# A change to a kernel

A Trainium2 kernel in raw Bass. Each change is traced through the code before it is run; then its result is given, and at the end why.

## The inputs

From the reference program:

~~~python
kernel_name = 'mk_seq_preln_d4_jaxref_r8_6b16f7'
~~~

The reference program's inputs, by name, type and shape:

~~~text
L0_attn_x: float32 [8, 512, 128]
L0_attn_Wq: float32 [128, 128]
L0_attn_Wk: float32 [128, 64]
L0_attn_Wv: float32 [128, 64]
L0_attn_memory: float32 [64, 64]
L0_attn_memory_norm: float32 [64]
L0_attn_memory_weight: float32 [1]
L0_ffn_gate_v: float32 [8, 128]
L0_ffn_gate_g: float32 [8]
L0_ffn_gate_b: float32 [8]
L0_ffn_w1_v: float32 [8, 512, 128]
L0_ffn_w1_g: float32 [8, 512]
L0_ffn_b1: float32 [8, 512]
L0_ffn_w2_v: float32 [8, 128, 512]
L0_ffn_w2_g: float32 [8, 128]
L0_ffn_b2: float32 [8, 128]
L1_attn_qK: float32 [128, 128]
L1_attn_qV: float32 [128, 128]
L1_attn_kK: float32 [128, 128]
L1_attn_kV: float32 [128, 128]
L1_attn_vK: float32 [128, 128]
L1_attn_vV: float32 [128, 128]
L1_attn_pK: float32 [128, 128]
L1_attn_pV: float32 [128, 128]
L1_attn_fK: float32 [512, 128]
L1_attn_fV: float32 [512, 128]
L1_ffn_Wg: float32 [128, 6]
L1_ffn_bg: float32 [6]
L1_ffn_W1: float32 [6, 128, 256]
L1_ffn_b1: float32 [6, 256]
L1_ffn_W2: float32 [6, 256, 128]
L1_ffn_b2: float32 [6, 128]
L2_attn_fw_in_w: float32 [512, 128]
L2_attn_fw_conv_w: float32 [256, 1, 4]
L2_attn_fw_conv_b: float32 [256]
L2_attn_fw_xproj_w: float32 [40, 256]
L2_attn_fw_dt_w: float32 [256, 8]
L2_attn_fw_dt_b: float32 [256]
L2_attn_fw_Alog: float32 [256, 16]
L2_attn_fw_Dp: float32 [256]
L2_attn_fw_out_w: float32 [128, 256]
L2_attn_bw_in_w: float32 [512, 128]
L2_attn_bw_conv_w: float32 [256, 1, 4]
L2_attn_bw_conv_b: float32 [256]
L2_attn_bw_xproj_w: float32 [40, 256]
L2_attn_bw_dt_w: float32 [256, 8]
L2_attn_bw_dt_b: float32 [256]
L2_attn_bw_Alog: float32 [256, 16]
L2_attn_bw_Dp: float32 [256]
L2_attn_bw_out_w: float32 [128, 256]
L2_attn_proj_w: float32 [128, 256]
L2_attn_proj_b: float32 [128]
L2_attn_ln_w: float32 [128]
L2_attn_ln_b: float32 [128]
L2_ffn_gate_W: float32 [128, 8]
L2_ffn_W1: float32 [8, 128, 64]
L2_ffn_b1: float32 [8, 64]
L2_ffn_W2: float32 [8, 64, 128]
L2_ffn_b2: float32 [8, 128]
L2_ffn_Ws1: float32 [128, 64]
L2_ffn_bs1: float32 [64]
L2_ffn_Ws2: float32 [64, 128]
L2_ffn_bs2: float32 [128]
L2_ffn_route_scale: float32 []
L3_attn_Wq: float32 [128, 128]
L3_attn_Wk: float32 [128, 128]
L3_attn_Wv: float32 [128, 128]
L3_ffn_gate_w: float32 [16, 128]
L3_ffn_expert_bias: float32 [16]
L3_ffn_w_gate: float32 [16, 128, 128]
L3_ffn_w_up: float32 [16, 128, 128]
L3_ffn_w_down: float32 [16, 128, 128]
L3_ffn_shared_gate_w: float32 [128, 128]
L3_ffn_shared_up_w: float32 [128, 128]
L3_ffn_shared_down_w: float32 [128, 128]
~~~

## The kernel

This version passes the check below. Parts that the changes do not touch are left out, as marked.

~~~python
from contextlib import ExitStack
import concourse.bass as bass
from concourse import mybir
F32 = mybir.dt.float32
BF16 = mybir.dt.bfloat16
ALU = mybir.AluOpType
ACT = mybir.ActivationFunctionType
AX = mybir.AxisListType
P = 128
NB = 8
L = 512
T = NB * L
NT = T // P
TC = L // P
D = 128
# ... lines 16 to 20 left out
def chunk(c):
    return bass.ds(c * L, L)
# ... lines 23 to 31 left out
def stage_setup(nc, S, inp, fs):
    pending, clears = S.pending, S.clears
    S.pending, S.clears, S.n_cleared = [], [], len(clears)
    with nc.Block() as block:
# ... lines 36 to 44 left out
        def _(dve):
# ... lines 46 to 51 left out
            for sem, count in S.setup_primes + [p for f in fs.values() for p in f.primes]:
# ... lines 53 to 73 left out
def layer_norm(nc, S, src, dst, aside=None, affine=None):
# ... lines 75 to 77 left out
    S.pending, S.clears, S.primes = [], [], []
# ... lines 79 to 81 left out
    shifted = S.sem(f"ln_shifted{call}") if affine is not None else None
    with ExitStack() as ctx:
        def sb(name, shape, dt=F32):
            return ctx.enter_context(nc.sbuf_tensor(f"ln_{name}{call}", shape, dt))
        sq = [sb(f"sq{k}", [P, L]) for k in range(2)]
        parts, rows = sb("parts", [P, 96], BF16), sb("rows", [96, P], BF16)
        rest, std, v, rstd = (sb(n, [P, NT]) for n in ("rest", "std", "v", "rstd"))
        ring = ctx.enter_context(nc.psum_tensor(f"ln_ring{call}", [P, 4, L], F32))
        var = ctx.enter_context(nc.psum_tensor(f"ln_var{call}", [P, NT], F32))
        turned = ctx.enter_context(nc.psum_tensor(f"ln_turned{call}", [96, P], F32))
# ... lines 92 to 100 left out
        def _(pe):
            def means(c):
                pe.wait_ge(S.ln_centered, base + c + 1)
                nc.tensor.matmul(ring[:, c % 4, :], S.mean_w[:, :], src[:, chunk(c)],
# ... lines 105 to 121 left out
            nc.tensor.matmul(turned[:, :], parts[:, :], S.ident_b[:, :], start=True, stop=True).then_inc(S.ln_turned, 1)
# ... lines 123 to 131 left out
        def _(dve):
            for sem, count in primes:
                dve.sem_inc(sem, count)
            for c in range(NB):
                dve.wait_ge(S.ln_mean, base + c + 1)
                nc.vector.tensor_tensor(dst[:, chunk(c)], src[:, chunk(c)], ring[:, c % 4, :],
                                        ALU.subtract).then_inc(S.ln_centered, 1)
                if aside is not None:
# ... lines 140 to 142 left out
            nc.vector.tensor_scalar(v[:, :], var[:, :], EPS, None, ALU.add)
# ... lines 144 to 146 left out
            chain(nc.vector.tensor_scalar(v[:, :], v[:, :], -0.5, 1.5, ALU.mult, ALU.add))
            chain(nc.vector.tensor_tensor(rstd[:, :], rstd[:, :], v[:, :], ALU.mult))
            chain(nc.vector.tensor_copy(parts[:, 0:NT], rstd[:, :]))
            chain(nc.vector.tensor_tensor(rest[:, :], rstd[:, :], parts[:, 0:NT], ALU.subtract))
            nc.vector.tensor_copy(parts[:, SELW:SELW + NT], rest[:, :]).then_inc(S.ln_split, 1)
            dve.wait_ge(S.ln_split, call + 1)
            nc.vector.tensor_tensor(parts[:, 2 * SELW:2 * SELW + NT], rest[:, :], parts[:, SELW:SELW + NT],
                                    ALU.subtract).then_inc(S.ln_rstd, 1)
            dve.wait_ge(S.ln_turned, call + 1)
            nc.vector.tensor_copy(rows[:, :], turned[:, :]).then_inc(S.ln_rows, 1)
            def add_shifted(c):
                dve.wait_ge(shifted, c + 1)
                nc.vector.tensor_tensor(S.x[:, chunk(c)], S.x[:, chunk(c)], dst[:, chunk(c)], ALU.add)
            for c in range(NB):
                dve.wait_ge(S.ln_spread, base + c + 1)
                nc.vector.tensor_tensor(dst[:, chunk(c)], dst[:, chunk(c)], ring[:, c % 4, :],
                                        ALU.mult).then_inc(S.ln_normed, 1)
                if affine is not None and c >= 2:
                    add_shifted(c - 2)
            if affine is not None:
                add_shifted(NB - 2)
                add_shifted(NB - 1)
            if aside is not None:
                aside.vector(dve, NB)
        @block.scalar
        def _(act):
            for c in range(NB):
                act.wait_ge(S.ln_centered, base + c + 5)
                act.wait_ge(S.ln_var, base + c + 1)
                nc.scalar.activation(sq[c % 2][:, :], dst[:, chunk(c)], ACT.Square).then_inc(S.ln_squared, 1)
            act.wait_ge(S.ln_var, base + NB + 2)
            nc.scalar.activation(std[:, :], var[:, :], ACT.Sqrt, bias=S.eps[:, 0:1]).then_inc(S.ln_std, 1)
            if aside is not None:
                aside.scalar(act)
            if affine is not None:
                gain, offset = affine
                for c in range(NB):
                    act.wait_ge(S.ln_normed, base + c + 5)
                    nc.scalar.activation(dst[:, chunk(c)], dst[:, chunk(c)], ACT.Identity, bias=offset, scale=gain
                                         ).then_inc(shifted, 1)
        @block.gpsimd
        def _(pool):
# ... lines 189 to 192 left out
            if aside is not None:
                aside.gpsimd(pool)
def layer_norm_twice(nc, S, src, once, twice):
# ... lines 196 to 198 left out
    S.pending, S.primes = [], []
    clears, S.clears = S.clears, []
# ... lines 201 to 204 left out
    with ExitStack() as ctx:
        def sb(name, shape, dt=F32):
            return ctx.enter_context(nc.sbuf_tensor(f"ln2_{name}{call}", shape, dt))
# ... lines 208 to 210 left out
        rest = sb("rest", [P, 2, NT])
        std, v, rstd = sb("std", [P, 2, NT]), sb("v", [P, 2, NT]), sb("rstd", [P, 2, NT])
        ring = ctx.enter_context(nc.psum_tensor(f"ln2_ring{call}", [P, 4, L], F32))
        var = ctx.enter_context(nc.psum_tensor(f"ln2_var{call}", [P, NT], F32))
        turned = ctx.enter_context(nc.psum_tensor(f"ln2_turned{call}", [96, 2, P], F32))
# ... lines 216 to 224 left out
        def _(pe):
            def means(c):
                pe.wait_ge(S.ln_centered, base + c + 1)
                nc.tensor.matmul(ring[:, c % 4, :], S.mean_w[:, :], src[:, chunk(c)],
# ... lines 229 to 245 left out
            for j in range(2):
                last = nc.tensor.matmul(turned[:, j, :], parts[:, j, :], S.ident_b[:, :], start=True, stop=True)
# ... lines 248 to 259 left out
        def _(dve):
# ... lines 261 to 263 left out
            for c in range(NB):
                dve.wait_ge(S.ln_mean, base + c + 1)
                nc.vector.tensor_tensor(once[:, chunk(c)], src[:, chunk(c)], ring[:, c % 4, :],
# ... lines 267 to 269 left out
            nc.vector.tensor_scalar(v[:, 0, :], var[:, :], EPS, None, ALU.add)
            nc.vector.tensor_scalar(v[:, 1, :], var[:, :], 1.0 + EPS, EPS * EPS, ALU.mult, ALU.add)
# ... lines 272 to 274 left out
            chain(nc.vector.tensor_scalar(v[:, :, :], v[:, :, :], -0.5, 1.5, ALU.mult, ALU.add))
            chain(nc.vector.tensor_tensor(rstd[:, :, :], rstd[:, :, :], v[:, :, :], ALU.mult))
            chain(nc.vector.tensor_copy(parts[:, :, 0:NT], rstd[:, :, :]))
            chain(nc.vector.tensor_tensor(rest[:, :, :], rstd[:, :, :], parts[:, :, 0:NT], ALU.subtract))
            nc.vector.tensor_copy(parts[:, :, SELW:SELW + NT], rest[:, :, :]).then_inc(S.ln_split, 1)
            dve.wait_ge(S.ln_split, call + 1)
            nc.vector.tensor_tensor(parts[:, :, 2 * SELW:2 * SELW + NT], rest[:, :, :], parts[:, :, SELW:SELW + NT],
                                    ALU.subtract).then_inc(S.ln_rstd, 1)
            dve.wait_ge(S.ln_turned, call + 1)
            nc.vector.tensor_copy(rows[:, :, :], turned[:, :, :]).then_inc(S.ln_rows, 1)
            for c in range(NB):
                dve.wait_ge(S.ln_spread, base + c + 1)
                nc.vector.tensor_tensor(twice[:, chunk(c)], once[:, chunk(c)], ring[:, 2 * (c % 2) + 1, :], ALU.mult)
                nc.vector.tensor_tensor(once[:, chunk(c)], once[:, chunk(c)], ring[:, 2 * (c % 2), :],
                                        ALU.mult).then_inc(S.ln_normed, 1)
        @block.scalar
        def _(act):
            for c in range(NB):
                act.wait_ge(S.ln_centered, base + c + 5)
                act.wait_ge(S.ln_var, base + c + 1)
                nc.scalar.activation(sq[c % 2][:, :], once[:, chunk(c)], ACT.Square).then_inc(S.ln_squared, 1)
# ... lines 296 to 304 left out
def mixture(nc, S, f):
    E, EG, K, kind = f.E, f.EG, f.K, f.kind
    U, R, LAG = len(f.units), 4, 2
    gated = f.units[0].up is not None
# ... lines 309 to 316 left out
    HN, QN = NT // 2, NT // 4
    RANKS = E + 13
    PER = -(-RANKS // U)
    TURN_AT = LAG + 1
# ... lines 321 to 323 left out
    S.pending, S.clears, S.primes = [], [], []
# ... lines 325 to 328 left out
    with ExitStack() as ctx:
        def sb(name, shape, dt=F32):
            return ctx.enter_context(nc.sbuf_tensor(f"{f.name}_{name}", shape, dt))
        def ps(name, shape):
            return ctx.enter_context(nc.psum_tensor(f"{f.name}_{name}", shape, F32))
        gates_b = sb("gates_b", [96, T], BF16)
        gates_f = sb("gates_f", [96, T]) if f.b2 is not None else None
        sq = [sb(f"sq{k}", [P, L]) for k in range(2)]
        root_parts, root_rows = sb("root_parts", [P, 96], BF16), sb("root_rows", [96, P], BF16)
        root_rest = sb("root_rest", [P, NT])
        std, v, rstd = sb("std", [P, NT]), sb("v", [P, NT]), sb("rstd", [P, NT])
        lg, score, key = sb("lg", [P, NT, E]), sb("score", [P, NT, E]), sb("key", [P, NT, E])
        beats = sb("beats", [P, NT, E, E], BF16)
        rank, picked = sb("rank", [P, NT, E]), sb("picked", [P, NT, E])
        top, total = sb("top", [P, NT]), sb("total", [P, NT])
        gate, rest = sb("gate", [P, NT, EG]), sb("rest", [P, NT, EG])
        parts = sb("parts", [P, NT, 96], BF16)
        a, s = sb("a", [P, R, L]), sb("s", [P, R, L])
        m = sb("m", [P, R, L]) if gated else None
        hid = ps("hid", [P, 4, L])
        spread = ps("spread", [P, 2, L])
        y = ps("y", [P, L])
        turned = ps("turned", [96, TC, P])
        ring = hid
        var, root_turned = spread[:, 0, 0:NT], spread[0:96, 0, P:2 * P]
# ... lines 354 to 373 left out
        def _(pe):
            def means(c):
                pe.wait_ge(S.ln_centered, base + c + 1)
                nc.tensor.matmul(ring[:, c % 4, :], S.mean_w[:, :], S.x[:, chunk(c)],
# ... lines 378 to 394 left out
            def turn(c):
# ... lines 396 to 398 left out
                for t in range(TC):
                    last = nc.tensor.matmul(turned[:, t, :], parts[:, c * TC + t, :], S.ident_b[:, :],
# ... lines 401 to 430 left out
            for n in range(NB * U + LAG):
                if n < NB * U:
# ... lines 433 to 438 left out
                    if gated:
                        nc.tensor.matmul(hid[:, 2 * (n % 2), :], unit.w1, h[:, chunk(c)], start=True, stop=True)
                        nc.tensor.matmul(hid[:, 2 * (n % 2) + 1, :], unit.up, h[:, chunk(c)], start=True, stop=True
                                         ).then_inc(f.hidden, 1)
                    else:
                        nc.tensor.matmul(hid[:, n % 4, :], unit.w1, h[:, chunk(c)], start=True, stop=True
                                         ).then_inc(f.hidden, 1)
                if n >= LAG:
                    c, u = divmod(n - LAG, U)
# ... lines 448 to 451 left out
                    pe.wait_ge(f.scaled, n - LAG + 1)
                    nc.tensor.matmul(y[:, :], f.units[u].w2, s[:, (n - LAG) % R, :], start=(u == 0),
                                     stop=(u == U - 1 and f.b2 is None)).then_inc(f.used, 1)
                    if u == U - 1 and f.b2 is not None:
                        pe.wait_ge(f.turned_copied_f, c + 1)
                        nc.tensor.matmul(y[:, :], f.b2, gates_f[:, chunk(c)], start=False,
                                         stop=True).then_inc(f.summed, 1)
                if n < NB * U:
                    c, u = divmod(n, U)
                    g = group_of[u]
                    if groups[g][0] == u:
# ... lines 463 to 470 left out
                        nc.tensor.matmul(spread[:, k % 2, :], f.units[u].gate, gates_b[:, chunk(c)],
# ... lines 472 to 475 left out
        def _(act):
# ... lines 477 to 483 left out
            def copy_gates(c):
                act.wait_ge(f.turned_done, c + 1)
                nc.scalar.activation(gates_b[:, chunk(c)], turned[:, :, :].rearrange("p t n -> p (t n)"),
                                     ACT.Copy).then_inc(f.turned_copied, 1)
            for c in range(NB):
                act.wait_ge(S.ln_centered, base + c + 5)
                act.wait_ge(S.ln_var, base + c + 1)
                nc.scalar.activation(sq[c % 2][:, :], h[:, chunk(c)], ACT.Square).then_inc(S.ln_squared, 1)
# ... lines 492 to 496 left out
            for n in range(NB * U):
# ... lines 498 to 503 left out
                nc.scalar.activation(a[:, n % R, :], hid[:, slot, :], f.func,
                                     bias=unit.bias if unit.bias is not None else 0.0,
                                     scale=unit.scale if unit.scale is not None else 1.0).then_inc(f.activated, 1)
# ... lines 507 to 509 left out
        def _(pool):
# ... lines 511 to 516 left out
            if f.b2 is not None:
                for c in range(NB):
                    pool.wait_ge(f.turned_copied, c + 1)
                    nc.gpsimd.tensor_copy(gates_f[:, chunk(c)], gates_b[:, chunk(c)]).then_inc(f.turned_copied_f, 1)
        @block.vector
        def _(dve):
            step = Chain(dve, f.step, f.prep_steps)
            def normalise(c):
                dve.wait_ge(f.logits_done, c + 1)
                dve.wait_ge(S.ln_spread, base + c + 1)
                nc.vector.tensor_tensor(h[:, chunk(c)], h[:, chunk(c)], ring[:, c % 4, :],
                                        ALU.mult).then_inc(S.ln_normed, 1)
            def take_logits(n):
# ... lines 530 to 532 left out
                if kind in ("mask", "softmax"):
                    dve.wait_ge(f.logits_read, n + 1)
                    step(nc.vector.tensor_tensor(key[:, half(n), :], lg[:, half(n), :], rows(f.router_bias, HN), ALU.add))
# ... lines 536 to 539 left out
            def rank_step(n, k):
                t = quarter(n)
                if k == 0:
# ... lines 543 to 545 left out
                    elif kind == "sigmoid_bias":
                        dve.wait_ge(f.score_done, n // 2 + 1)
                        step(nc.vector.tensor_tensor(key[:, t, :], score[:, t, :], rows(f.router_bias, QN), ALU.add))
# ... lines 549 to 557 left out
                elif k == E + 1:
                    step(nc.vector.tensor_reduce(rank[:, t, :], beats[:, t, :, :], AX.X, ALU.add))
# ... lines 560 to 562 left out
                elif k <= E + 8:
# ... lines 564 to 570 left out
                    elif k == E + 5:
                        step(nc.vector.tensor_reduce(total[:, t], picked[:, t, :], AX.X, ALU.add))
# ... lines 573 to 587 left out
            def scale(n):
# ... lines 589 to 599 left out
                if u == 0 and c >= 1:
                    add(c - 1)
            def add(c):
                if f.b2 is not None:
                    dve.wait_ge(f.summed, c + 1)
                else:
                    dve.wait_ge(f.used, U * c + U)
                nc.vector.tensor_tensor(S.x[:, chunk(c)], S.x[:, chunk(c)], y[:, :], ALU.add).then_inc(f.added, 1)
            for sem, count in primes:
                dve.sem_inc(sem, count)
            for c in range(NB):
                dve.wait_ge(S.ln_mean, base + c + 1)
                nc.vector.tensor_tensor(h[:, chunk(c)], S.x[:, chunk(c)], ring[:, c % 4, :],
# ... lines 613 to 615 left out
            nc.vector.tensor_scalar(v[:, :], var, EPS, None, ALU.add)
# ... lines 617 to 619 left out
            chain(nc.vector.tensor_scalar(v[:, :], v[:, :], -0.5, 1.5, ALU.mult, ALU.add))
            chain(nc.vector.tensor_tensor(rstd[:, :], rstd[:, :], v[:, :], ALU.mult))
            chain(nc.vector.tensor_copy(root_parts[:, 0:NT], rstd[:, :]))
            chain(nc.vector.tensor_tensor(root_rest[:, :], rstd[:, :], root_parts[:, 0:NT], ALU.subtract))
            nc.vector.tensor_copy(root_parts[:, SELW:SELW + NT], root_rest[:, :]).then_inc(S.ln_split, 1)
            dve.wait_ge(S.ln_split, call + 1)
            nc.vector.tensor_tensor(root_parts[:, 2 * SELW:2 * SELW + NT], root_rest[:, :],
                                    root_parts[:, SELW:SELW + NT], ALU.subtract).then_inc(S.ln_rstd, 1)
# ... lines 628 to 652 left out
            add(NB - 1)
# ... lines 654 to 696 left out
    S.at = s
    S.setup_primes += [(s.maxed, 3), (s.exp_done, 2), (s.pv_done, 2), (s.evacuated, 2)]
def attend(nc, S, a):
# ... lines 700 to 702 left out
    with ExitStack() as ctx:
        def sb(name, shape, dt=F32):
            return ctx.enter_context(nc.sbuf_tensor(f"{a.name}_{name}", shape, dt))
        def ps(name, shape):
            return ctx.enter_context(nc.psum_tensor(f"{a.name}_{name}", shape, F32))
# ... lines 708 to 720 left out
        st = ps("st", [P, 2, 2 * L])
        sc = ps("sc", [P, 3, L])
        pv = ps("pv", [P, L])
# ... lines 724 to 749 left out
        def _(sp):
            def load(b, g, k, first=False):
# ... lines 752 to 759 left out
                for i in range(3):
                    r = 3 * DH * i
                    sp.dma_start(q[k][r:r + 3 * DH, 4 * g:4 * g + 4, :],
                                 a.q_rows[4 * g:4 * g + 4, :, chunk(b)].rearrange("h r n -> r h n")
                                 ).then_inc(s.stack[k][g], 16)
                    for j in range(3):
                        sp.dma_start(kk[k][r + DH * j:r + DH * j + DH, n * g:n * g + n, :],
                                     a.k_rows[n * g:n * g + n, DH * i:DH * i + DH, chunk(b)].rearrange("h r n -> r h n")
# ... lines 768 to 773 left out
            def load_v(b, k, first=False):
# ... lines 775 to 777 left out
                sp.dma_start(v_in[k][:, :, :], a.v[chunk(b), :].rearrange("(t p) c -> p t c", p=P)
# ... lines 779 to 864 left out
        def _(pe):
# ... lines 866 to 927 left out
            def body(b, A, B, k):
                for w, bb, wb, odd in waves(b, A, B):
                    kb = k ^ odd
                    for j in range(4):
                        if bb is not None:
# ... lines 933 to 943 left out
                        if j % 2 == 1:
# ... lines 945 to 947 left out
                            elif bb is not None:
# ... lines 949 to 951 left out
        def _(act):
# ... lines 953 to 964 left out
            def body(b, A, B, k):
                for w, bb, wb, odd in waves(b, A, B):
                    if bb is not None:
# ... lines 968 to 1007 left out
def store_parts(sp, dst, c, parts, sem):
    for i in range(3):
        sp.dma_start(dst[:, DH * i:DH * i + DH, chunk(c)], parts[:, i, :]).then_inc(sem, 16)
# ... lines 1011 to 1015 left out
    s.projected = sem("pj_projected")
    s.copied = sem("pj_copied")
# ... lines 1018 to 1020 left out
    S.pj = s
    S.setup_primes += [(s.copied, 3), (s.q_parts, 2), (s.k_parts, 2), (s.stored[0], STORES), (s.stored[1], STORES)]
def layer0_attention(nc, S, inp, f):
    a = new_attention(nc, S, "a0", 8, False)
    KV = a.KVH * DH
    with ExitStack() as ctx:
        def sb(name, shape, dt=F32):
            return ctx.enter_context(nc.sbuf_tensor(f"p0_{name}", shape, dt))
# ... lines 1029 to 1043 left out
def layer0_project(nc, S, a, w, f):
# ... lines 1045 to 1048 left out
    sigma, summed, inverted, widened, spread_inv, retrieved, num_copied, merged = (
        sem(f"m0_{n}") for n in ("sigma", "den", "inverted", "widened", "spread", "num", "num_copied", "merged"))
    step, k_step = sem("m0_step"), sem("m0_k_step")
    squared, counted, rooted, gained, listed, copied_out = (
        sem(f"m0_wn_{n}") for n in ("squared", "summed", "rooted", "gained", "diagonal", "spread"))
# ... lines 1054 to 1059 left out
    with ExitStack() as ctx:
        def sb(name, shape, dt=F32):
            return ctx.enter_context(nc.sbuf_tensor(f"p0_{name}", shape, dt))
        def ps(name, shape):
            return ctx.enter_context(nc.psum_tensor(f"p0_{name}", shape, F32))
# ... lines 1065 to 1074 left out
        qk_ps, v_ps = ps("qk_ps", [P, 2, L]), ps("v_ps", [P, TC, P])
        q_ps, k_ps = qk_ps[:, 0, :], qk_ps[:, 1, :]
        num, spread, den = ps("num", [P, L]), ps("spread", [P, L]), ps("den", [P, TC, 2])
        sums = ps("sums", [P, 48])
# ... lines 1079 to 1081 left out
        def _(sp):
            for c in range(NB):
                k = c % 2
                sp.wait_ge(s.copied, 3 * c + 6)
                sp.dma_start(a.v[chunk(c), :].rearrange("(t p) n -> p t n", p=P), vf[k][:, :, :]
# ... lines 1087 to 1094 left out
        def _(pe):
            def project(c):
                pe.wait_ge(s.copied, 3 * c + 1)
                nc.tensor.matmul(q_ps, w.q[:, :], S.h[:, chunk(c)], start=True, stop=True).then_inc(s.projected, 1)
                pe.wait_ge(s.copied, 3 * c + 2)
                nc.tensor.matmul(k_ps, w.kv[:, :], S.h[:, chunk(c)], start=True, stop=True).then_inc(s.projected, 1)
# ... lines 1101 to 1105 left out
            def denominators(c):
# ... lines 1107 to 1112 left out
                last.then_inc(summed, 1)
# ... lines 1114 to 1154 left out
        def _(act):
            act.wait_ge(w.loaded, w.count)
            nc.scalar.activation(S.w_mem[:, :], S.w_mem[:, :], ACT.Sigmoid).then_inc(opened, 1)
            def copy_num(c):
                act.wait_ge(retrieved, c + 1)
                if c >= 1:
                    act.wait_ge(merged, c)
# ... lines 1162 to 1214 left out
        def _(dve):
# ... lines 1216 to 1223 left out
            def elu(c):
                k = c % 2
                dve.wait_ge(expd, c + 1)
                if c >= 1:
                    dve.wait_ge(summed, c)
                    dve.wait_ge(retrieved, c)
                chain(nc.vector.tensor_scalar(sg[:, :], e[k][:, :], 1.0, None, ALU.add))
# ... lines 1231 to 1233 left out
                nc.vector.scalar_tensor_tensor(out=sg[:, :], in0=sg[:, :], scalar=-2.0, in1=high[k][:, :],
                                               op0=ALU.mult, op1=ALU.add).then_inc(sigma, 1)
            def invert(c):
                dve.wait_ge(summed, c + 1)
# ... lines 1238 to 1240 left out
            def merge(c):
                dve.wait_ge(spread_inv, c + 1)
                dve.wait_ge(num_copied, c + 1)
                chain(nc.vector.tensor_tensor(inv[:, :], num_f[:, :], spread[:, :], ALU.mult))
                nc.vector.scalar_tensor_tensor(out=S.x[:, chunk(c)], in0=inv[:, :], scalar=S.w_mem[:, 0:1],
                                               in1=S.x[:, chunk(c)], op0=ALU.mult, op1=ALU.add).then_inc(merged, 1)
# ... lines 1247 to 1262 left out
            nc.vector.tensor_scalar(S.w_dot[:, :], S.w_mem[:, :], -1.0, 1.0, ALU.mult, ALU.add)
            for c in range(NB):
# ... lines 1265 to 1268 left out
                if c >= 1:
                    merge(c - 1)
# ... lines 1271 to 1273 left out
            merge(NB - 1)
            scale_w2(1)
def combine(nc, S, a, dst, weight=None):
# ... lines 1277 to 1280 left out
    with ExitStack() as ctx:
# ... lines 1282 to 1285 left out
        rows = a.pv.rearrange("b g (j r) n -> (b g j) r n", j=4)
        block = ctx.enter_context(nc.Block())
        @block.sync
        def _(sp):
            sp.dma_start(den[:, :], rows[:, DH, :]).then_inc(den_loaded, 16)
            for b in range(NB):
                if b >= 4:
                    sp.wait_ge(multiplied, b - 3)
                sp.dma_start(num[:, b % 4, :], rows[H * b:H * b + H, 0:DH, :]).then_inc(num_loaded[b % 4], 16)
        @block.gpsimd
        def _(pool):
            nc.gpsimd.memset(pick[:, :, :], 0.0).then_inc(picked, 1)
            pool.wait_ge(picked, 1)
            view = pick[:, :, :].rearrange("k b (h d) -> k (b h) d", d=DH)
            nc.gpsimd.affine_select(out=view, in_=view, compare_op=ALU.not_equal, fill=1.0, base=0,
                                    pattern=[[-1, P], [0, DH]], channel_multiplier=1).then_inc(picked, 1)
        @block.tensor
        def _(pe):
            pe.wait_ge(picked, 2)
            pe.wait_ge(inverse, 1)
            for b in range(NB):
                if b >= 4:
                    pe.wait_ge(multiplied, b - 3)
                nc.tensor.matmul(inv[:, b % 4, :], pick[:, b, :], den[:, :], start=True, stop=True).then_inc(spread, 1)
        @block.vector
        def _(dve):
            dve.wait_ge(den_loaded, 16)
            nc.vector.reciprocal(den[:, :], den[:, :]).then_inc(inverse, 1)
            for b in range(NB):
                dve.wait_ge(num_loaded[b % 4], 16 * (b // 4 + 1))
                dve.wait_ge(spread, b + 1)
                to = dst[:, b * L:(b + 1) * L]
                if weight is None:
                    nc.vector.tensor_tensor(to, num[:, b % 4, :], inv[:, b % 4, :], ALU.mult).then_inc(multiplied, 1)
                else:
                    nc.vector.tensor_tensor(num[:, b % 4, :], num[:, b % 4, :], inv[:, b % 4, :], ALU.mult
                                            ).then_inc(inverse, 1)
                    dve.wait_ge(inverse, b + 2)
                    nc.vector.scalar_tensor_tensor(out=to, in0=num[:, b % 4, :], scalar=weight, in1=to,
                                                   op0=ALU.mult, op1=ALU.add).then_inc(multiplied, 1)
def pattention_semaphores(S):
    s, sem = State(), S.sem
    s.calls = s.step_base = 0
    s.h_copied = sem("pt_h")
    s.scored = sem("pt_scored")
    s.negated = sem("pt_negated")
    s.expd = sem("pt_expd")
    s.normed = sem("pt_normed")
    s.turned = sem("pt_turned")
    s.taken = sem("pt_taken")
    s.summed = sem("pt_summed")
    s.merged = sem("pt_merged")
    s.step = sem("pt_step")
    S.pt = s
    S.setup_primes += [(s.expd, 2), (s.turned, 4), (s.taken, 2), (s.summed, 2), (s.merged, 1)]
def pattention(nc, S, name, src, keys, values, groups, a=None, merge=None):
    s, pj = S.pt, S.pj
    call = s.calls
    s.calls += 1
    nt = sum(groups)
    ng = len(groups)
    first = [sum(groups[:g]) for g in range(ng)]
    scale = float(D) ** -0.5
    c0, t0 = NB * call, NT * call
    if a is not None:
        pc, s0 = NB * pj.calls, 4 * STORES * pj.calls
        pj.calls += 1
    with ExitStack() as ctx:
        def sb(n, shape, dt=F32):
            return ctx.enter_context(nc.sbuf_tensor(f"{name}_{n}", shape, dt))
        def ps(n, shape):
            return ctx.enter_context(nc.psum_tensor(f"{name}_{n}", shape, F32))
        hc = [sb(f"h{k}", [P, L]) for k in range(2)]
        prob = sb("prob", [P, 4, nt, P])
        turned = [sb(f"turned{k}", [P, nt, L]) for k in range(2)]
        top, neg, total, inv = (sb(n, [P, 4, ng]) for n in ("top", "neg", "total", "inv"))
        sc, tp = ps("sc", [P, 2, L]), ps("tp", [P, 2, L])
        if a is not None:
            qf, kf, vf = ([sb(f"{n}f{k}", [P, L]) for k in range(2)] for n in "qkv")
            qp, kp = ([sb(f"{n}p{k}", [P, 3, L], BF16) for k in range(2)] for n in "qk")
# ... lines 1366 to 1372 stand in the diff
        if a is not None:
            @block.sync
            def _(sp):
                with sp.Fori(0, NB // 2) as i:
                    for k in range(2):
                        c = 2 * i + k
                        sp.wait_ge(pj.copied, 3 * (pc + c) + 6)
                        alone(sp, S)
                        sp.dma_start(a.v[chunk(c), :].rearrange("(t p) n -> p t n", p=P),
                                     vf[k][:, :].rearrange("p (t n) -> p t n", t=TC)).then_inc(pj.stored[k], 16)
                        sp.wait_ge(pj.q_parts, pc + c + 3)
                        alone(sp, S)
                        store_parts(sp, a.q_rows, c, qp[k], pj.stored[k])
                        sp.wait_ge(pj.k_parts, pc + c + 3)
                        alone(sp, S)
                        store_parts(sp, a.k_rows, c, kp[k], pj.stored[k])
                for k in range(2):
                    sp.wait_ge(pj.stored[k], s0 + STORES * (NB // 2 + 1))
        @block.gpsimd
        def _(pool):
            def copy_h(c):
                if c >= 2:
                    pool.wait_ge(s.scored, t0 + 4 * (c - 2) + 4)
                alone(pool, S)
                nc.gpsimd.tensor_copy(hc[c % 2][:, :], src[:, chunk(c)]).then_inc(s.h_copied, 1)
            def split_k(c):
                k = c % 2
                pool.wait_ge(pj.copied, 3 * (pc + c) + 5)
                pool.wait_ge(pj.stored[k], s0 + STORES * (c // 2) + STORES)
                alone(pool, S)
                chain = Chain(pool, pj.k_step, 3 * c)
                split3(chain, nc.gpsimd, kf[k][:, :], k_rest[:, :], kp[k],
                       lambda: alone(pool, S)).then_inc(pj.k_parts, 1)
            copy_h(0)
            copy_h(1)
            for c in range(NB):
                if c + 2 < NB:
                    copy_h(c + 2)
                if a is not None:
                    split_k(c)
        @block.tensor
        def _(pe):
            def project(c, n):
                k = c % 2
                pe.wait_ge(pj.copied, 3 * (pc + c) + n + 1)
                if n < 2:
                    nc.tensor.matmul(outs[n][:, :], values[n], turned[k][:, n, :], start=True, stop=True
                                     ).then_inc(pj.projected, 1)
                    return
                for t in range(TC):
                    last = nc.tensor.matmul(outs[2][:, t * P:(t + 1) * P], turned[k][:, 2, t * P:(t + 1) * P], values[2],
# ... lines 1424 to 1429 stand in the diff
                if u < NT:
                    k, t = u // 4 % 2, u % 4
                    if t == 0:
                        pe.wait_ge(s.h_copied, c0 + u // 4 + 1)
                    pe.wait_ge(s.expd, t0 + u + 1)
                    nc.tensor.matmul(sc[:, u % 2, 0:nt * P], hc[k][:, t * P:(t + 1) * P], keys, start=True,
                                     stop=True).then_inc(s.scored, 1)
                if u >= 2:
                    v = u - 2
                    pe.wait_ge(s.normed, t0 + v + 1)
                    pe.wait_ge(s.taken, t0 + v + 1)
                    for n in range(nt):
# ... lines 1442 to 1460 stand in the diff
        def _(act):
            def take(c, n):
                k = c % 2
                act.wait_ge(pj.projected, 3 * (pc + c) + n + 1)
                if n == 0:
                    act.wait_ge(pj.q_parts, pc + c + 1)
                elif n == 1:
                    act.wait_ge(pj.k_parts, pc + c + 1)
                else:
                    act.wait_ge(pj.stored[k], s0 + STORES * (c // 2) + STORES)
                nc.scalar.activation((qf, kf, vf)[n][k][:, :], outs[n][:, :], ACT.Copy).then_inc(pj.copied, 1)
            for u in range(NT + 2):
                if u < NT:
                    act.wait_ge(s.negated, t0 + u + 1)
                    act.wait_ge(s.turned, t0 + u + 1)
                    for g in range(ng):
                        last = nc.scalar.activation(
                            prob[:, u % 4, first[g]:first[g] + groups[g], :],
                            sc[:, u % 2, first[g] * P:(first[g] + groups[g]) * P].rearrange("p (n m) -> p n m", m=P),
                            ACT.Exp, bias=neg[:, u % 4, g:g + 1], scale=scale,
                            accum_out=total[:, u % 4, g:g + 1])
                    last.then_inc(s.expd, 1)
                if u >= 2:
                    v = u - 2
                    c = v // 4
                    k = c % 2
                    act.wait_ge(s.turned, t0 + v + 5)
                    if v % 4 == 0:
                        act.wait_ge(s.summed, c0 + c + 1)
                    nc.scalar.activation(turned[k][:, :, (v % 4) * P:(v % 4 + 1) * P],
                                         tp[:, v % 2, 0:nt * P].rearrange("p (n m) -> p n m", m=P),
                                         ACT.Copy).then_inc(s.taken, 1)
                if a is not None and u >= 6 and (u - 6) % 4 < 3:
                    take((u - 6) // 4, (u - 6) % 4)
            if a is not None:
                for n in range(3):
                    take(NB - 1, n)
        @block.vector
        def _(dve):
            def negate(u):
                dve.wait_ge(s.scored, t0 + u + 1)
                chain = Chain(dve, s.step, s.step_base + max(2 * u - 1, 0))
                chain(nc.vector.tensor_reduce(top[:, u % 4, :],
                                              sc[:, u % 2, 0:nt * P].rearrange("p (g m) -> p g m", g=ng), AX.X, ALU.max))
                nc.vector.tensor_scalar(neg[:, u % 4, :], top[:, u % 4, :], -scale, None, ALU.mult
                                        ).then_inc(s.negated, 1)
            def norm(u):
                dve.wait_ge(s.expd, t0 + u + 3)
                chain = Chain(dve, s.step, s.step_base + 2 * u + (2 if u < NT - 1 else 1))
                chain(nc.vector.reciprocal(inv[:, u % 4, :], total[:, u % 4, :]))
                for g in range(ng):
                    p = prob[:, u % 4, first[g]:first[g] + groups[g], :]
                    last = nc.vector.tensor_scalar(p, p, inv[:, u % 4, g:g + 1], None, ALU.mult)
# ... lines 1514 to 1520 stand in the diff
                    dve.wait_ge(pj.copied, 3 * (pc + c) + 4)
                    dve.wait_ge(pj.stored[k], s0 + STORES * (c // 2) + STORES)
                    nc.vector.tensor_copy(qp[k][:, 0, :], qf[k][:, :]).then_inc(pj.q_step, 1)
                    return
                dve.wait_ge(pj.q_step, pj.q_steps + 3 * c + step)
                if step == 1:
                    nc.vector.tensor_tensor(q_rest[:, :], qf[k][:, :], qp[k][:, 0, :], ALU.subtract).then_inc(pj.q_step, 1)
                elif step == 2:
                    nc.vector.tensor_copy(qp[k][:, 1, :], q_rest[:, :]).then_inc(pj.q_step, 1)
# ... lines 1530 to 1546 stand in the diff
        s.step_base += 2 * NT
def layer1_attention(nc, S, inp):
    a = new_attention(nc, S, "a1", 16, True)
    s = S.pt
    with ExitStack() as ctx:
        def sb(n, shape, dt=F32):
            return ctx.enter_context(nc.sbuf_tensor(f"a1_{n}", shape, dt))
        g = sb("g", [D, T])
        keys, fkeys, pkeys = sb("keys", [D, 3 * P]), sb("fkeys", [D, 4 * P]), sb("pkeys", [D, P])
        values, fvalues, pvalues = sb("values", [P, 3, D]), sb("fvalues", [P, 4, D]), sb("pvalues", [P, D])
        s.loaded = S.sem("a1_loaded")
        loads = [(keys[:, 0:P], inp["a1_qKT"]), (keys[:, P:2 * P], inp["a1_kKT"]), (keys[:, 2 * P:], inp["a1_vKT"]),
                 (values[:, 0, :], inp["L1_attn_qV"]), (values[:, 1, :], inp["L1_attn_kV"]),
                 (values[:, 2, :], inp["L1_attn_vV"]), (pkeys[:, :], inp["a1_pKT"]), (pvalues[:, :], inp["L1_attn_pV"]),
                 (fkeys[:, :], inp["a1_fKT"]), (fvalues[:, :, :], inp["L1_attn_fV"].rearrange("(n p) c -> p n c", p=P))]
        S.pending = [(dst, src, s.loaded) for dst, src in loads] + S.pending
        s.loaded_count = 16 * len(loads)
        layer_norm_twice(nc, S, S.x, S.h, g)
        pattention(nc, S, "a1q", g, keys[:, :], [values[:, n, :] for n in range(3)], [1, 1, 1], a=a)
# ... lines 1566 to 1577 stand in the diff
        pattention(nc, S, "a1f", S.h, fkeys[:, :], [fvalues[:, n, :] for n in range(4)], [4], merge=merge_outer)
LOG1P = ((1.0091787943684127, 1.1116931889027009), (-0.08503787137606685, 3.273833261641785),
         (-1.43055840539456, 2.7158022586526567), (-2.329466773006516, 0.4346164918572432))
LOG1P_SCALE = 0.0051261021233726485
def layer2_mamba(nc, S, inp):
    sem = S.sem
    INNER, STATES, RANK, TAPS = 2 * D, 16, D // 16, 4
    H2 = INNER // P
    UNITS = 2 * NB
    LAG = 3
    BY_POOL = (2, 4, 6, 11, 13, 15)
    COPY_AT = {3: 2, 5: 4, 11: 11, 14: 13, 15: 15}
    with ExitStack() as ctx:
        def sb(n, shape, dt=F32):
            return ctx.enter_context(nc.sbuf_tensor(f"a2_{n}", shape, dt))
        proj, small = sb("proj", [P, H2, D]), sb("small", [P, 3])
        loaded, prepared, limited = (sem(f"a2_{n}") for n in ("loaded", "prepared", "limited"))
        cols = {}
        width = 0
        for name, n in (("in", 2 * INNER), ("xproj", H2 * (96 + RANK)), ("out", H2 * D), ("dt_b", H2),
                        ("conv_b", H2), ("Dp", H2), ("Alog", H2 * STATES)):
            cols[name] = (width, width + n)
            width += n
        pack = [sb(f"pack{d}", [P, width]) for d in range(2)]
        def w(d, name):
            lo, hi = cols[name]
            return pack[d][:, lo:hi]
        taps = [sb(f"taps{d}", [P, TAPS, INNER]) for d in range(2)]
        dt_w = [sb(f"dt_w{d}", [96 + RANK, INNER]) for d in range(2)]
        diag = [sb(f"diag{d}", [P, H2, P]) for d in range(2)]
        neg_a = [sb(f"neg_a{d}", [P, H2 * STATES]) for d in range(2)]
        shifts = sb("shifts", [P, len(LOG1P)])
        for d, (pk, cv, dw) in enumerate(((inp["a2_fw_packT"], inp["a2_fw_convT"], inp["a2_fw_dtT"]),
                                          (inp["a2_bw_packT"], inp["a2_bw_convT"], inp["a2_bw_dtT"]))):
            S.pending += [(pack[d][:, :], pk, loaded),
                          (taps[d][:, :, :].rearrange("p j c -> p (j c)"), across(cv, TAPS * INNER), loaded),
                          (dt_w[d][96:, :], dw, loaded)]
        S.pending += [(proj[:, :, :].rearrange("p k c -> p (k c)"), inp["a2_projT"], loaded),
                      (small[:, :], inp["a2_smallT"], loaded)]
        class Prepare:
            def vector(self, dve, c):
                if c == 0:
                    for q, (shift, _) in enumerate(LOG1P):
                        nc.vector.memset(shifts[:, q:q + 1], shift)
                if c == 6:
                    dve.wait_ge(loaded, 8 * 16)
                    for d in range(2):
                        nc.vector.tensor_scalar(w(d, "Alog"), w(d, "Alog"), 88.0, None, ALU.min).then_inc(limited, 1)
                    for d in range(2):
                        for k in range(H2):
                            nc.vector.tensor_scalar(diag[d][:, k, :], S.ident[:, :], w(d, "Dp")[:, k:k + 1], None,
                                                    ALU.mult)
                if c == NB:
                    dve.wait_ge(prepared, 2)
                    for d in range(2):
                        nc.vector.tensor_scalar(neg_a[d][:, :], neg_a[d][:, :], -1.0, None, ALU.mult)
            def scalar(self, act):
                act.wait_ge(limited, 2)
                for d in range(2):
                    nc.scalar.activation(neg_a[d][:, :], w(d, "Alog"), ACT.Exp).then_inc(prepared, 1)
            def gpsimd(self, pool):
                pool.wait_ge(loaded, 8 * 16)
                for d in range(2):
                    nc.gpsimd.tensor_tensor(
                        taps[d][:, :, :], taps[d][:, :, :],
                        w(d, "in")[:, 0:INNER].rearrange("p (o c) -> p o c", o=1).to_broadcast([P, TAPS, INNER]),
                        ALU.mult)
        layer_norm(nc, S, S.x, S.h, Prepare())
        with ExitStack() as inner:
            def si(n, shape, dt=F32):
                return inner.enter_context(nc.sbuf_tensor(f"a2_{n}", shape, dt))
            capped_a = [si(f"capped_a{d}", [P, H2, STATES]) for d in range(2)]
            peak = si("peak", [P, H2, 1])
            u, sz, delta = (si(n, [P, 2, H2, L]) for n in ("u", "sz", "delta"))
            soft_t, soft_r = (si(n, [P, H2, L]) for n in ("soft_t", "soft_r"))
            xp = si("xp", [96 + RANK, L])
            spread = si("spread", [P, 4, 4, L])
            decay = si("decay", [P, 4, H2, L])
            g = si("g", [P, 8, H2, L])
            du_s, pd = si("du_s", [P, H2, L]), si("pd", [P, 2, H2, L])
# ... lines 1658 to 1732 left out
            def pe_unit(b, d, first, last_unit, ahead=True, projects=True):
                U = 2 * b + d
                nb, nd = (b, 1) if d == 0 else (b + 1, 0)
                for n in range(STATES):
# ... lines 1737 to 1744 left out
                    if n >= LAG:
                        pe_gate_sum(U, d, n - LAG)
                    elif not first:
                        pe_gate_sum(U - 1, 1 - d, STATES - LAG + n)
# ... lines 1749 to 1838 left out
            def dve_factor(d, V, q):
# ... lines 1840 to 1844 left out
                nc.vector.scalar_tensor_tensor(bank[:, :, :] if q == len(LOG1P) - 1 else delta[:, d, :, :],
                                               bank[:, :, :], LOG1P[q][1],
                                               soft_t[:, :, :] if q == 0 else delta[:, d, :, :], ALU.add, ALU.mult
                                               ).then_inc(multiplied, 1)
            def dve_delta(d, V):
                chain = Chain(nc.vector, dve_step, STEPS_DVE * V)
                nc.vector.wait_ge(multiplied, len(LOG1P) * (V + 1))
                chain(nc.vector.scalar_tensor_tensor(delta[:, d, :, :], bank[:, :, :], LOG1P_SCALE, soft_r[:, :, :],
                                                     ALU.mult, ALU.add))
# ... lines 1854 to 1871 left out
            def dve_scan(U, d, n):
# ... lines 1873 to 1876 left out
                for k in range(H2):
                    nc.vector.wait_ge(drive_done, H2 * s + k + 1)
                    nc.vector.tensor_tensor_scan(g[:, n % 8, k, way], decay[:, n % 4, k, way],
                                                 drive[:, k, way], 0.0, ALU.mult, ALU.add).then_inc(scanned, 1)
# ... lines 1881 to 1884 left out
            def dve_o(b, d, U):
                nc.vector.wait_ge(o_summed, U + 1)
                wait(nc.vector, p_summed, b)
                nc.vector.tensor_tensor(o[:, d, :], bank[:, 0, :], h_of(b), ALU.add).then_inc(o_done, 1)
# ... lines 1889 to 1957 left out
            def _(pe):
# ... lines 1959 to 1972 left out
                for n in range(STATES - LAG, STATES):
# ... lines 1974 to 2017 left out
        layer_norm(nc, S, S.h, S.h, affine=(small[:, 1:2], small[:, 2:3]))
MASKED_PROB = 1e-9
def layer3_attention(nc, S, inp):
# ... lines 2021 to 2025 left out
    with ExitStack() as ctx:
        def sb(n, shape, dt=F32):
            return ctx.enter_context(nc.sbuf_tensor(f"a3_{n}", shape, dt))
# ... lines 2029 to 2032 left out
        constant, later, used, summed, added = (
            sem(f"a3_{n}") for n in ("constant", "later", "used", "summed", "added"))
# ... lines 2035 to 2057 left out
        def _(pe):
# ... lines 2059 to 2083 left out
            def products(n):
# ... lines 2085 to 2098 left out
                if n == N - 1:
                    pe.wait_ge(used, N)
                    pe.sem_inc(summed, 1)
            def masked_products(i):
# ... lines 2103 to 2107 left out
                last.then_inc(summed, 1)
# ... lines 2109 to 2172 left out
        def _(dve):
# ... lines 2174 to 2183 left out
            def invert(n):
# ... lines 2185 to 2187 left out
                chain(nc.vector.tensor_reduce(total[:, n % 2, :], e[:, n % 4, :, :].rearrange("p b w -> p w b"),
                                              AX.X, ALU.add))
                nc.vector.reciprocal(total[:, n % 2, :], total[:, n % 2, :]).then_inc(inverted, 1)
            def add(i):
                dve.wait_ge(summed, i + 1)
                x = S.x[:, :].rearrange("p (b s) -> p b s", s=L)[:, :, i * P:(i + 1) * P]
                nc.vector.tensor_tensor(x, x, out(i), ALU.add).then_inc(added, 1)
            nc.vector.memset(const[:, :], MASKED_PROB).then_inc(constant, 1)
            centre(0)
            for n in range(N):
# ... lines 2198 to 2200 left out
                if n == N - 2:
                    add(0)
            for i in range(1, TC):
                add(i)
        @block.gpsimd
        def _(pool):
            def sum_later():
                pool.wait_ge(copied, len(groups))
                nc.gpsimd.tensor_tensor(rest_v[1][:, :, :], v[:, 2, :, :], v[:, 3, :, :], ALU.add).then_inc(later, 1)
                pool.wait_ge(later, 1)
                nc.gpsimd.tensor_tensor(rest_v[0][:, :, :], v[:, 1, :, :], rest_v[1][:, :, :],
                                        ALU.add).then_inc(later, 1)
# ... lines 2213 to 2231 left out
def new_mixture(S, name, kind, E, EG, K, func, units, factor=1.0, prep_steps=0):
# ... lines 2233 to 2252 left out
    f.summed = sem(f"{name}_summed")
# ... lines 2254 to 2263 left out
def load_b2(S, f, b2, src, E, shared=None):
    for part in range(3):
        load(S, f, b2[SELW * part:SELW * part + E, :], src)
        if shared is not None:
# ... lines 2268 to 2340 left out
def build(nc, inp, out, stages):
    S = State()
    with ExitStack() as ctx:
        def sb(name, shape, dt=F32):
            return ctx.enter_context(nc.sbuf_tensor(name, shape, dt))
# ... lines 2346 to 2350 left out
        S.sem = sem
        S.pending, S.clears, S.primes, S.setup_primes = [], [], [], []
        S.ln_calls = 0
        S.x = sb("x", [D, T])
        S.h = sb("h", [D, T])
        S.ones, S.mean_w, S.eps = sb("ones", [P, P]), sb("mean_w", [P, P]), sb("eps", [P, 1])
        S.ident, S.ident_b = sb("ident", [P, P]), sb("ident_b", [P, P], BF16)
        S.sel, S.sel_pair = sb("sel", [96, SELW, P], BF16), sb("sel_pair", [96, 4, P], BF16)
        S.x_loaded, S.setup_step, S.cleared = sem("x_loaded"), sem("setup_step"), sem("cleared")
        S.stored, S.passed = sem("stored"), sem("passed")
        S.ln_mean, S.ln_centered, S.ln_squared, S.ln_var = (sem(f"ln_{n}") for n in ("mean", "centered", "squared", "var"))
        S.ln_std, S.ln_rstd, S.ln_rows, S.ln_spread = (sem(f"ln_{n}") for n in ("std", "rstd", "rows", "spread"))
        S.ln_normed, S.ln_step, S.ln_turned, S.ln_split = (sem(f"ln_{n}") for n in ("normed", "step", "turned", "split"))
        n_lasting = len(handles)
        first = ExitStack()
        def sb_first(name, shape, dt=F32):
            return first.enter_context(nc.sbuf_tensor(name, shape, dt))
# ... lines 2368 to 2371 left out
        S.w_mem, S.w_dot = sb("w_mem", [P, 1]), sb("w_dot", [P, 1])
# ... lines 2373 to 2382 left out
        def sb_middle(name, shape, dt=F32):
            return middle.enter_context(nc.sbuf_tensor(name, shape, dt))
# ... lines 2385 to 2396 left out
        last = ExitStack()
        def sb_last(name, shape, dt=F32):
            return last.enter_context(nc.sbuf_tensor(name, shape, dt))
# ... lines 2400 to 2475 left out
~~~

## The check

Each version is built for the chip and then run in the instruction-level simulator with its race detector on. The run must end, and the outputs must be finite and agree with the reference within bounds. A version can fail by a data race, a semaphore race, a deadlock, NaN or inf, wrong values, a read of memory that it has not written, or a refusal by the build. The simulator fills memory that was never written with NaN and refuses most reads of bytes that still belong to an earlier tile.

## Change 1, to the kernel above

~~~diff
--- before.py
+++ after.py
@@ -1366,7 +1366,7 @@
             q_rest, k_rest = sb("q_rest", [P, L]), sb("k_rest", [P, L])
             outs = [ps(f"{n}_ps", [P, L]) for n in "qkv"]
         else:
-            y = ps("y", [P, L])
+            y = ps("y", [P, 2, L])
         block = ctx.enter_context(nc.Block())
         def tile(i, u):
             return t0 + 8 * i + u
@@ -1424,6 +1424,15 @@
                                             start=True, stop=True)
                 last.then_inc(pj.projected, 1)
                 pe.sem_inc(s.summed, 1)
+            def add_values(c, n):
+                if n == 0:
+                    pe.wait_ge(s.taken, t0 + 4 * c + 6)
+                    if c >= 2:
+                        pe.wait_ge(s.merged, s.merged_base + c)
+                last = nc.tensor.matmul(y[:, c % 2, :], values[n], turned[c % 2][:, n, :], start=(n == 0),
+                                        stop=(n == nt - 1))
+                if n == nt - 1:
+                    last.then_inc(s.summed, 1)
             if s.loaded_count:
                 pe.wait_ge(s.loaded, s.loaded_count)
             for u in range(NT + 2):
@@ -1442,19 +1451,16 @@
                         last = nc.tensor.transpose(tp[:, v % 2, n * P:(n + 1) * P], prob[:, v % 4, n, :],
                                                    S.ident[:, :])
                     last.then_inc(s.turned, 1)
-                    if v % 4 == 3:
-                        c = v // 4
-                        k = c % 2
+                    if a is not None and v % 4 == 3:
                         pe.wait_ge(s.taken, t0 + v + 3)
-                        if a is None:
-                            pe.wait_ge(s.merged, s.merged_base + c + 1)
-                            for n in range(nt):
-                                last = nc.tensor.matmul(y[:, :], values[n], turned[k][:, n, :], start=(n == 0),
-                                                        stop=(n == nt - 1))
-                            last.then_inc(s.summed, 1)
+                if a is None and u >= 6 and (u - 6) % 4 < nt:
+                    add_values((u - 6) // 4, (u - 6) % 4)
                 if a is not None and u >= 5 and (u - 5) % 4 < 3:
                     project((u - 5) // 4, (u - 5) % 4)
-            if a is not None:
+            if a is None:
+                for n in range(nt):
+                    add_values(NB - 1, n)
+            else:
                 project(NB - 1, 1)
                 project(NB - 1, 2)
         @block.scalar
@@ -1514,7 +1520,7 @@
                 last.then_inc(s.normed, 1)
             def finish(c):
                 dve.wait_ge(s.summed, c0 + c + 3)
-                merge(dve, c, y)
+                merge(dve, c, y[:, c % 2, :])
             def split_q(c, step):
                 k = c % 2
                 if step == 0:
@@ -1530,17 +1536,19 @@
                 else:
                     nc.vector.tensor_tensor(qp[k][:, 2, :], q_rest[:, :], qp[k][:, 1, :], ALU.subtract
                                             ).then_inc(pj.q_parts, 1)
+            LAG = 5 + nt
             negate(0)
             for u in range(NT):
                 if u < NT - 1:
                     negate(u + 1)
                 norm(u)
-                if a is None and u % 4 == 2 and u > 4:
-                    finish(u // 4 - 1)
+                if a is None and u >= LAG and (u - LAG) % 4 == 0:
+                    finish((u - LAG) // 4)
                 if a is not None and u >= 7:
                     split_q((u - 7) // 4, (u - 7) % 4)
             if a is None:
-                finish(NB - 1)
+                for c in range((NT - 1 - LAG) // 4 + 1, NB):
+                    finish(c)
             else:
                 for step in range(NT - 7, 4 * NB):
                     split_q(step // 4, step % 4)
@@ -1566,12 +1574,12 @@
         attend(nc, S, a)
         combine(nc, S, a, g)
         def merge_inner(dve, c, y):
-            nc.vector.tensor_tensor(g[:, chunk(c)], S.h[:, chunk(c)], y[:, :], ALU.add).then_inc(s.merged, 1)
+            nc.vector.tensor_tensor(g[:, chunk(c)], S.h[:, chunk(c)], y, ALU.add).then_inc(s.merged, 1)
         s.merged_base = 0
         pattention(nc, S, "a1p", g, pkeys[:, :], [pvalues[:, :]], [1], merge=merge_inner)
         layer_norm(nc, S, g, S.h)
         def merge_outer(dve, c, y):
-            nc.vector.tensor_tensor(g[:, chunk(c)], g[:, chunk(c)], y[:, :], ALU.add).then_inc(s.merged, 1)
+            nc.vector.tensor_tensor(g[:, chunk(c)], g[:, chunk(c)], y, ALU.add).then_inc(s.merged, 1)
             dve.wait_ge(s.merged, s.merged_base + c + 2)
             nc.vector.tensor_tensor(S.x[:, chunk(c)], S.x[:, chunk(c)], g[:, chunk(c)], ALU.add)
         s.merged_base = NB
~~~

### Trace

1. The diff, hunk by hunk.
 - Allocation: for `a is None`, `y` grows from `[P, L]` to `[P, 2, L]`.
 - PE: a new `add_values(c, n)` does one value matmul into `y[:, c % 2, :]`. It waits on `s.taken`, and on `s.merged` from c = 2, and increments `s.summed`.
 - PE loop: the burst at `v % 4 == 3` goes, together with its waits on taken (for `a is None`) and merged. `add_values` is spread over trips u >= 6, and chunk 7 comes after the loop.
 - `finish`: it passes `y[:, c % 2, :]` to `merge`.
 - DVE: `finish` moves to `LAG = 5 + nt`, with a computed tail.
 - `merge_inner` and `merge_outer` use `y` without slicing it.

2. PSUM space and shape. One bank is 2 KiB per partition, or 512 fp32. `sc` takes two banks, `tp` two and `y` two, six of eight; `layer1_attention` itself holds only SBUF tensors. `y[:, c % 2, :]` is exactly one bank, `[P, 512]`. DVE reads one PSUM input beside `S.h` or `g` in SBUF, so the operands are legal. The merge functions receive an AP of `[P, L]`, the same shape as `g[:, chunk(c)]`, and both of them were updated.

3. Does every chunk get all of its value matmuls?
 - a1p, nt = 1: `(u - 6) % 4 < 1` gives u = 6, 10, ..., 30, which is c = 0..6. The next would be u = 34, but the loop ends at 33. The tail does c = 7.
 - a1f, nt = 4: u = 6..9 is c = 0, u = 18..21 is c = 3, u = 30..33 is c = 6, and the tail does c = 7 with n = 0..3.
 Each chunk is complete, in order and never twice.

4. Is `turned` fully written before it is read? `taken` starts with a prime of 2, so the take of v leaves t0 + v + 3. For v = 4c + 3 that is t0 + 4c + 6, exactly the new wait at n = 0. Later n follow it on the PE queue. The removed wait had the same value, so nothing is lost. For `a is not None` the old `pe.wait_ge(s.taken, t0 + v + 3)` stays. The dropped `c` and `k` have no other printed use there, as `project` defines its own `k`.

5. Can ACT overwrite `turned[c % 2]` while the spread-out matmuls still read it? ACT writes chunk c + 2 from v = 4(c + 2), after `act.wait_ge(s.summed, c0 + (c + 2) + 1)`. With prime 2 and eight increments per call, summed reaches c0 + c + 3 only when the last matmul of chunk c completes. The tensor-engine page of the Trainium skill says matmuls complete in program order, so that one increment covers n = 0..3. For c = 0 of a1f the base is 16: it starts at 18, and the wait for chunk 2 is 19.

6. Is bank reuse in `y` ordered? Merged is primed with 1, and merge(c) leaves base + c + 2. `add_values(c, 0)` for c >= 2 waits for base + c, which is merge(c - 2), the last reader of that same bank. In a1p with base 0, c = 2 waits for 2, which is prime plus merge(0). In a1f the count enters at 9 and base is 8, so c = 2 waits for 10, again merge(0), and c = 7 waits for 15, which is merge(5). Chunks 0 and 1 use separate fresh banks and need no merge. While PE writes chunk c + 1, DVE reads chunk c in the other bank, so the collision condition of the PSUM page is not met.

7. The accumulation group of a1f now stays open across score matmuls and transposes. Those write `sc` and `tp`. The PSUM page says `start` clears written bits over the 2 KiB bank of its own output only. Neither shares a bank with `y`, and chunk c + 1 starts only after chunk c has ended, in the other bank anyway. The partial sum survives.

8. DVE placement.
 - nt = 1: LAG = 6, so finish at u = 6, 10, ..., 30 covers c = 0..6. The tail is `range(25 // 4 + 1, 8)`, which is 7.
 - nt = 4: LAG = 9, so finish at u = 9, 13, ..., 29 covers c = 0..5. The tail is `range(22 // 4 + 1, 8)`, which is 6 and 7.
 `finish(c)` waits for summed c0 + c + 3, which is the last matmul of its own chunk. The `Chain` bases count only the negate and norm steps, whose order is unchanged, and merge does not touch `s.step`.

9. Can DVE and PE wait on each other in a1f? At DVE trip 9, `negate(10)` needs score 10, which PE issues after trip 9 and its `add_values(0, 3)`; the following `finish(0)` therefore waits for work already issued. PE trip 10 needs exp 8 and norm 8, both earlier than `finish(0)`. PE trip 14 waits for merge(0), but its transpose of v = 12 already needed norm(12), which DVE issues after `finish(0)`. The same distances hold at a middle c: finish at 4c + 9, reuse at PE 4c + 14.

10. ACT in that loop. The take of v = 8 in trip 10 waits for chunk 0's sum, issued at PE trip 9. PE trip 9 needs norm(7) and, for v = 7, taken t0 + 8, the take of v = 5 in ACT trip 7. All of these precede ACT trip 10. For nt = 1, `finish(0)` at DVE trip 6 needs PE trip 6, which needs norm(4) and the take of v = 3 in ACT trip 5. That take needs transpose 3 from PE trip 5. No ring forms.

11. The tail of a1f. PE after trip 33 waits for taken t0 + 34, the take of v = 31 in ACT trip 33, and for merged 15. Merge(5) was done at DVE trip 29 on a sum from PE trip 29. `finish(6)` then gets the sum from PE trip 33, whose transpose of v = 31 needs norm(31), issued before the DVE tail. `finish(7)` follows the PE tail.

12. Does merge in a1p overwrite `g` before Pool has copied it? `merge_inner` writes chunk c of `g`. The scores of chunk c waited on `h_copied` for c, and the sum follows from them, so the copy of that chunk is finished. Pool's copies running ahead read chunks c + 1 and beyond. In a1f the source is `S.h`, which no merge writes. `merge_outer` waits for merged base + c + 2, its own increment, before reading `g`.

13. Semaphore order. Only DVE increments merged, and only PE increments summed past its prime, both in queue order, so no wait can be met by another increment. No fault was found. The riskiest access is the start matmul on reused `y[:, c % 2, :]`, closed by `pe.wait_ge(s.merged, s.merged_base + c)`. The forecast is that the version passes.

Verdict before the run: it passes the check (chance of passing: 95 in 100).

### Result

The version passed the check. It also gave the right result on a Trainium2 chip.

## Why change 1 passed

A near version failed with a data race:

~~~text
RaceCondition: Single-core race (core 0)
READ(a1q_turned0) without proper synchronization with prior op WRITE(a1q_turned0) which is Activation instruction #697, but this READ is only synchronized with Activation instructions through #693.
Prior Instruction I-11470 : ACT Activation wait:S[pt_turned]>=7 out=[dt.float32@a1q_turned0_set+256:[[1536, 128], [512, 3], [1, 128]]] in=[dt.float32@a1q_tp_set:[[1024, 128], [1, 384]], 0, 1, 0] func=ActivationFunctionType.Copy  update:S[pt_taken]++1
[cut]
~~~

From that version to this one:

~~~diff
--- before.py
+++ after.py
@@ -1452,4 +1452,6 @@
                                                    S.ident[:, :])
                     last.then_inc(s.turned, 1)
+                    if a is not None and v % 4 == 3:
+                        pe.wait_ge(s.taken, t0 + v + 3)
                 if a is None and u >= 6 and (u - 6) % 4 < nt:
                     add_values((u - 6) // 4, (u - 6) % 4)
~~~

The easiest place to break was the block at `v % 4 == 3`. Its `pe.wait_ge(s.taken, t0 + v + 3)` served both branches, while the new `add_values` carries its own wait only for `a is None`. The a1q call still runs `project(0, 0)` in the same PE trip, u = 5, and reads all of `turned[0][:, 0, :]`.

With a prime of 2, the take of v = 3 leaves `s.taken` at 6, which is the kept wait's value. Without it, the last taken wait in that trip is `t0 + v + 1` = 4, which covers takes only through v = 1. The `pj.copied` wait in `project` concerns the projection outputs, not `turned`.

The near version's message agrees. The unordered write went to `a1q_turned0_set+256`, column block 2, and waited for `pt_turned` >= 7, so it is the take of v = 2. The READ was ordered only through Activation instruction #693, before #697. The deciding rule, that a read must be synchronized through the other engine's write, here by a wait reaching the write's own increment, rests on the message and the counts in the code.

For the new path, `pe.wait_ge(s.taken, t0 + 4 * c + 6)` gives the same value. `pe.wait_ge(s.merged, s.merged_base + c)` orders reuse of each `y` bank. The simulator run passed, and the version also gave the right result on the chip.

The trace in hindsight. The forecast was right. Step 4 decided it: the new wait equals the removed one, and for `a is not None` the old one stays. It did not work out what that kept line protects in `project`: the wait of 4 in trip 5 stops at v = 1, so the takes of v = 2 and v = 3 need it. Steps 5 and 6 closed reuse of `turned` and `y`; their values 19, 10 and 15 recount correctly, as do the loop ranges in steps 3 and 8. The pass settles the deadlock doubts of steps 9 to 11 for these runs. No step rested on a guess; step 4 limited its claim about `c` and `k` to printed uses.

To carry over. When a block shared by two branches is split up and its wait moves into a helper for one branch, list every reader that relied on that wait and recount, with primes, which write the other branch's remaining waits reach.
